# A change to a kernel

A Trainium2 kernel in Tile for eight cores. Each change is traced through the code before it is run; then its result is given, and at the end why.

## The inputs

From the reference program:

~~~python
kernel_name = 'mk_conv_preact_d1_conv_nchw128_r4_14a504'
_drawn_inputs = setup_float32
def setup_float32(seed: int=0):
    np.random.seed(seed)
    _w = jnp.asarray
    def _rec_inputs():
        import jax
        import jax.numpy as jnp
        _gk = jax.random.key(0)
        x = -0.0003957 + 1 * jax.random.normal(jax.random.fold_in(_gk, 1), (32, 32, 56, 56), jnp.float32)
        return x
    x = _rec_inputs()
    def _L0_conv_setup():
        import jax, jax.numpy as jnp
        import numpy as np
        DILATED_KS = (7, 7)
        SCALING = 1.0
        GROUPS = 1
        STRIDE = (1, 1)
        PADDING = (3, 3)
        def construct_kernel(weight, P):
            Hk, Wk = DILATED_KS
            lim_h, lim_w = (Hk // 2, Wk // 2)
            O, Cg, K = weight.shape
            ph = jnp.clip(P[0] * SCALING, -lim_h, lim_h) + lim_h
            pw = jnp.clip(P[1] * SCALING, -lim_w, lim_w) + lim_w
            ih = jnp.floor(ph).astype(jnp.int32)
            iw = jnp.floor(pw).astype(jnp.int32)
            rh = ph - ih
            rw = pw - iw
            cidx = jnp.broadcast_to(jnp.arange(Cg)[:, None], (Cg, K))
            kern = jnp.zeros((O, Cg, Hk, Wk), dtype=weight.dtype)
            corners = [(0, 0, (1 - rh) * (1 - rw)), (0, 1, (1 - rh) * rw), (1, 0, rh * (1 - rw)), (1, 1, rh * rw)]
            for di, dj, frac in corners:
                kern = kern.at[:, cidx, ih + di, iw + dj].add(weight * frac[None], mode='drop')
            return kern
        key = jax.random.key(0)
        k1, k2, k3, k4 = jax.random.split(key, 4)
        x = jax.random.normal(k1, (32, 32, 56, 56), dtype=jnp.float32)
        weight = jax.random.normal(k2, (32, 32, 9), dtype=jnp.float32) * 0.05
        P = jax.random.normal(k3, (2, 32, 9), dtype=jnp.float32)
        bias = jax.random.normal(k4, (32,), dtype=jnp.float32) * 0.05
        return {'x': x, 'weight': weight, 'P': P, 'bias': bias}
    _L0_conv_all = _L0_conv_setup()
    _L0_conv_in = {k: v for k, v in _L0_conv_all.items() if k in ('weight', 'P', 'bias')}
    del _L0_conv_all
    return {'x': x, 'L0_conv_weight': _L0_conv_in['weight'], 'L0_conv_P': _L0_conv_in['P'], 'L0_conv_bias': _L0_conv_in['bias']}
def setup_float32(seed=0):
    import zlib
    import numpy as np
    out = dict(_drawn_inputs(seed))
    spreads = {}
    factors = {}
    for name, (base, spread) in spreads.items():
        noise = np.random.default_rng([zlib.crc32(name.encode()), seed]).standard_normal(out[name].shape)
        drawn = base * np.exp(spread * noise) if base else spread * noise
        out[name] = jnp.asarray(drawn.astype(out[name].dtype))
    for name, factor in factors.items():
        out[name] = (out[name] * factor).astype(out[name].dtype)
    return out
def setup_inputs():
    return {k: jnp.asarray(v).astype(jnp.bfloat16) for k, v in setup_float32(0).items()}
~~~

## The kernel

This version passes the check below.

~~~python
import numpy as np
import ml_dtypes
import concourse.bass as bass
from concourse import mybir
from concourse.libnrt import (
    PhysicalAddress,
    get_dma_mask_from_physical,
    logical_to_physical_core_id,
)
BF = mybir.dt.bfloat16
F32 = mybir.dt.float32
ALU = mybir.AluOpType
ACT = mybir.ActivationFunctionType
ENG = mybir.EngineType
CH = [16, 16, 10, 8, 6]
H = W = 56
HW = H * W
PW = 62
NP = 31
EPS = 1e-5
def input_shard_spec():
    return {"x": (("core_a", "core_b", "hbm"), None, None, None)}
def _consts():
    cols = {}
    parts = []
    at = 0
    def put(name, a):
        nonlocal at
        cols[name] = (at, at + a.shape[1])
        at += a.shape[1]
        full = np.zeros((128, a.shape[1]), np.float32)
        full[: a.shape[0]] = a
        parts.append(full)
    i1 = np.eye(34, dtype=np.float32)
    i2 = i1.copy()
    i2[:32] *= 0.25
    put("i1", i1)
    put("i2", i2)
    p = np.arange(128)
    c = p % 32
    put("sel", (c[:, None] == np.arange(32)[None, :]).astype(np.float32))
    g = (p // 32) % 2
    tau = np.arange(64) // 32
    o = np.arange(64) % 32
    diag = c[:, None] == o[None, :]
    put("m0", (diag & (g[:, None] == 1) & (tau[None, :] == 1)).astype(np.float32))
    put("m1", (diag & (g[:, None] == 0) & (tau[None, :] == 0)).astype(np.float32))
    b = p // 32
    half = p // 64
    put("rel", ((b[:, None] // 2 == half[None, :]) & (c[:, None] == c[None, :])).astype(np.float32))
    put("par", (b[:, None] % 2 == np.arange(2)[None, :]).astype(np.float32))
    put("y", np.tile(np.arange(7, dtype=np.float32) - 3, (128, 1)))
    return np.concatenate(parts, axis=1).astype(ml_dtypes.bfloat16), cols
def kernel(tc, ins, outs):
    nc = tc.nc
    x, wgt, P, bias = ins["x"], ins["L0_conv_weight"], ins["L0_conv_P"], ins["L0_conv_bias"]
    out = outs[0]
    cnp, ccol = _consts()
    cdram = nc.inline_tensor(cnp, "ktable")
    starts = [sum(CH[:k]) for k in range(len(CH))]
    K = len(CH)
    with (
        tc.sbuf_pool(name="s", bufs=1) as sp,
        tc.psum_pool(name="pw", bufs=1) as pw,
        tc.psum_pool(name="pc", bufs=7) as pc,
    ):
        wp = sp.tile([34, 288], BF, name="wp")
        ct = sp.tile([128, cnp.shape[1]], BF, name="ct")
        xt = sp.tile([128, HW], BF, name="xt")
        bt = sp.tile([128, 1], BF, name="bt")
        nc.scalar.dma_start(out=wp[0:32, :], in_=wgt[:].rearrange("o c k -> o (c k)"))
        nc.scalar.dma_start(out=wp[32:34, :], in_=P[:].rearrange("o c k -> o (c k)"))
        nc.scalar.dma_start(out=ct[:], in_=cdram[:])
        xf = x[:].rearrange("b c h w -> (b c) (h w)")
        for q in range(4):
            nc.sync.dma_start(out=xt[:, q * 784 : (q + 1) * 784], in_=xf[:, q * 784 : (q + 1) * 784])
        for b in range(4):
            nc.scalar.dma_start(out=bt[32 * b : 32 * b + 32, :], in_=bias[:].rearrange("(o u) -> o u", u=1))
        def cc_(name, p0=0, p1=128):
            a, b = ccol[name]
            return ct[p0:p1, a:b]
        dummy = sp.tile([128, 1], F32, name="dummy")
        nc.vector.memset(dummy[:], 1.0)
        nc.scalar.activation(dummy[:], dummy[:], ACT.Sqrt)
        epst = sp.tile([128, 1], F32, name="epst")
        nc.vector.memset(epst[:], EPS)
        xh = sp.tile([128, 2, NP, PW], BF, name="xh")
        nc.gpsimd.memset(xh[:].rearrange("p b r w -> p (b r w)").bitcast(F32), 0.0)
        zero = sp.tile([128, 224], BF, name="zero")
        nc.gpsimd.memset(zero[:], 0.0)
        wt = pw.tile([128, 3, 34], F32, name="wt")
        wv = wp[:].rearrange("p (c k) -> p k c", k=9)
        for s in range(3):
            for q in range(4):
                nc.tensor.matmul(wt[32 * q : 32 * q + 32, s, :], wv[:, min(4 * s + q, 8), :], cc_("i2" if s == 2 else "i1", 0, 34),
                                 start=True, stop=True, tile_position=(0, 32 * q))
        pcl = sp.tile([128, 3, 2], F32, name="pcl")
        nc.vector.tensor_scalar(pcl[:], wt[:, :, 32:34], -3.0, 3.0, ALU.max, ALU.min)
        hat = sp.tile([128, 6, 7], F32, name="hat")
        pcv = pcl[:].rearrange("p s d -> p (s d)")
        nc.vector.tensor_tensor(
            hat[:],
            pcv.unsqueeze(2).to_broadcast([128, 6, 7]),
            cc_("y").unsqueeze(1).to_broadcast([128, 6, 7]),
            ALU.subtract,
        )
        up = sp.tile([128, 6, 7], F32, name="up")
        nc.vector.tensor_scalar(up[:], hat[:], -1.0, 1.0, ALU.mult, ALU.add)
        nc.vector.scalar_tensor_tensor(up[:], hat[:], 1.0, up[:], ALU.add, ALU.min)
        hv = up[:].rearrange("p (s d) y -> p s d y", d=2)
        T = sp.tile([128, 3, 7, 32], BF, name="T")
        hyE = sp.tile([128, 3, 7, 32], BF, name="hyE")
        prod = sp.tile([128, 3, 7, 7, 32], BF, name="prod")
        for s in range(3):
            nc.scalar.activation(hyE[:, s], hv[:, s, 0, :].unsqueeze(2).to_broadcast([128, 7, 32]), ACT.Relu)
            nc.vector.scalar_tensor_tensor(
                T[:, s],
                hv[:, s, 1, :].unsqueeze(2).to_broadcast([128, 7, 32]),
                0.0,
                wt[:, s, 0:32].unsqueeze(1).to_broadcast([128, 7, 32]),
                ALU.max,
                ALU.mult,
            )
        for s in range(3):
            eng = nc.gpsimd if s == 2 else nc.vector
            eng.tensor_tensor(
                prod[:, s],
                T[:, s].unsqueeze(1).to_broadcast([128, 7, 7, 32]),
                hyE[:, s].unsqueeze(2).to_broadcast([128, 7, 7, 32]),
                ALU.mult,
            )
        wfull = sp.tile([128, 4, 7, 2, 32], BF, name="wfull")
        for a in range(4):
            wps = pc.tile([128, 512], F32, name="wps", tag="c")
            for tau in range(2):
                n = 2 * a + tau
                dst = lambda q: wps[32 * q : 32 * q + 32, 224 * tau : 224 * tau + 224]
                for s in range(3):
                    for q in range(4):
                        y = n - 1 + q % 2
                        if 0 <= y < 7:
                            nc.tensor.matmul(dst(q), cc_("sel"), prod[:, s, y].rearrange("p x o -> p (x o)"),
                                             start=s == 0, stop=s == 2, tile_position=(0, 32 * q))
                        elif s == 0:
                            nc.tensor.matmul(dst(q), cc_("sel"), zero[:], start=True, stop=True, tile_position=(0, 32 * q))
            src = wps[:, 0:448].rearrange("p (t x o) -> p x t o", t=2, x=7)
            if a % 2 == 0:
                nc.vector.tensor_copy(wfull[:, a], src)
            else:
                nc.scalar.copy(wfull[:, a], src)
        st = sp.tile([128, 8, 6], F32, name="st")
        for k in range(8):
            nc.vector.bn_stats(st[:, k, :], xt[:, 392 * k : 392 * k + 392])
        mv = sp.tile([128, 2], F32, name="mv")
        nc.vector.bn_aggr(mv[:], st[:].rearrange("p a b -> p (a b)"))
        std = sp.tile([128, 1], F32, name="std")
        nc.scalar.activation(std[:], mv[:, 1:2], ACT.Sqrt, bias=epst[:, 0:1])
        rstd = sp.tile([128, 1], F32, name="rstd")
        nc.vector.reciprocal(rstd[:], std[:])
        nmr = sp.tile([128, 1], F32, name="nmr")
        nc.vector.tensor_scalar(nmr[:], mv[:, 0:1], rstd[:, 0:1], -1.0, ALU.mult, ALU.mult)
        bm = sp.tile([128, 1], F32, name="bm")
        nc.vector.tensor_tensor(bm[:], mv[:, 0:1], bt[:], ALU.add)
        sdm = sp.tile([128, 2], BF, name="sdm")
        nc.vector.tensor_scalar(sdm[:], cc_("par"), std[:, 0:1], None, ALU.mult)
        rel = pw.tile([128, 2], F32, name="rel", tag="wt")
        nc.tensor.matmul(rel[:], cc_("rel"), sdm[:], start=True, stop=True)
        sIJ = sp.tile([128, 2], F32, name="sIJ")
        nc.vector.tensor_copy(sIJ[:], rel[:])
        wc = sp.tile([128, 2, 2, 64], BF, name="wc")
        for J in range(2):
            for e in range(2):
                nc.vector.scalar_tensor_tensor(
                    wc[:, J, e], cc_(f"m{e}"), sIJ[:, J : J + 1],
                    wfull[:, 1 + e, 3].rearrange("p t o -> p (t o)"), ALU.mult, ALU.add)
        xr = xt[:].rearrange("p (m g w) -> p m g w", g=2, w=W)
        splits = [(0, 10), (10, 28)]
        for m0, m1 in splits:
            for b in range(4):
                I, bp = b // 2, b % 2
                for g in range(2):
                    src = xr[32 * b : 32 * b + 32, m0:m1, 1 - g, :]
                    off = 2 if g == 0 else 1
                    p0 = 64 * I + 32 * g
                    dst = xh[p0 : p0 + 32, bp, m0 + off : m1 + off, 3:59]
                    ps = slice(32 * b, 32 * b + 32)
                    k = 2 * b + g
                    if k in (1, 4):
                        nc.scalar.activation(dst, src, ACT.Identity, bias=nmr[ps, 0:1], scale=rstd[ps, 0:1])
                    elif k == 6:
                        nc.gpsimd.tensor_scalar(dst, src, rstd[ps, 0:1], nmr[ps, 0:1], ALU.mult, ALU.add)
                    else:
                        nc.vector.tensor_scalar(dst, src, rstd[ps, 0:1], nmr[ps, 0:1], ALU.mult, ALU.add)
        order = [(a, dx) for a in range(4) for dx in range(7) if not (dx == 3 and a in (1, 2))] + [(1, 3), (2, 3)]
        osb, rv = [], []
        for k, n in enumerate(CH):
            R0, npair = starts[k] // 2, n // 2
            N = npair * W
            ps2 = [pc.tile([128, 512], F32, name=f"cv{I}", tag="c") for I in range(2)]
            for i, (a, dx) in enumerate(order):
                for I in range(2):
                    for J in range(2):
                        if dx == 3 and a in (1, 2):
                            lhsT = wc[64 * I : 64 * I + 64, J, a - 1, :]
                        else:
                            lhsT = wfull[64 * I : 64 * I + 64, a, dx].rearrange("p t o -> p (t o)")
                        rhs = xh[64 * I : 64 * I + 64, J, R0 + a : R0 + a + npair, dx : dx + W]
                        nc.tensor.matmul(
                            ps2[I][64 * J : 64 * J + 64, 0:N].rearrange("p (r w) -> p r w", w=W), lhsT, rhs,
                            start=i == 0, stop=i == len(order) - 1, tile_position=(64 * I, 64 * J))
            ok = sp.tile([128, n * W], BF, name=f"osb{k}")
            ov = ok[:].rearrange("p (r t w) -> p r t w", t=2, w=W)
            for J in range(2):
                for I in range(2):
                    b = 2 * I + J
                    for tau in range(2):
                        src = ps2[I][64 * J + 32 * tau : 64 * J + 32 * tau + 32, 0:N].rearrange("p (r w) -> p r w", w=W)
                        dst = ov[32 * b : 32 * b + 32, :, 1 - tau, :]
                        sc = bm[32 * b : 32 * b + 32, 0:1]
                        if I == 0:
                            nc.vector.tensor_scalar(dst, src, sc, None, ALU.add)
                        else:
                            nc.scalar.activation(dst, src, ACT.Identity, bias=sc, scale=1.0)
            osb.append(ok)
            rv.append(sp.tile([128, 7, n * W], BF, name=f"rv{k}"))
        of = out[:].rearrange("b c h w -> (b c) (h w)")
        orr = out[:].rearrange("(r b) c h w -> (b c) r (h w)", b=4)
        with tc.collective(replica_groups=[list(range(8))], shared_outs=[r[:] for r in rv], sems=K) as cc:
            for arm in tc.SwitchCoreId([ENG.Pool, ENG.SP], n=512):
                rank = arm.logical % 8
                root = arm.logical - rank
                me = arm.pa.phys
                phys = lambda lg: logical_to_physical_core_id(lg, arm.node_id_4, trn_type="TRN2")
                if rank != 0:
                    dst = phys(root)
                    pa = PhysicalAddress.from_phys(dst, node_id=arm.node_id_4)
                    mask = get_dma_mask_from_physical(me, dst)
                    for k in range(K):
                        cc.remote_dma(rv[k][:, rank - 1], osb[k][:], remote_sem=cc.sems[k],
                                      pid=pa.pnc, routing_id=pa.rid, dma_engine_mask=mask)
                else:
                    cc.wait_entry_barrier(synchronizes=[r[:] for r in rv])
                    tot = sum(bin(get_dma_mask_from_physical(phys(root + r), me)).count("1") for r in range(1, 8))
                    for k in range(K):
                        cc.wait_inc(cc.sems[k], tot, acquire=[rv[k][:]])
                    for k, n in enumerate(CH):
                        a, b = starts[k] * W, (starts[k] + n) * W
                        nc.sync.dma_start(out=of[0:128, a:b], in_=osb[k][:])
                        nc.sync.dma_start(out=orr[:, 1:8, a:b], in_=rv[k][:])
~~~

## The check

Each version is built for the chip and then run in the instruction-level simulator with its race detector on. The run must end, and the outputs must be finite and agree with the reference within bounds. A version can fail by a data race, a semaphore race, a deadlock, NaN or inf, wrong values, a read of memory that it has not written, or a refusal by the build. The simulator fills memory that was never written with NaN and refuses most reads of bytes that still belong to an earlier tile. Tile gives a tile its slot at its first write; tiles of one tag take their slots in the order in which the code first writes them, while other ready work may be reordered; a deadlock over slots is found when the kernel is built.

## Change 1, to the kernel above

~~~diff
--- before.py
+++ after.py
@@ -12,7 +12,9 @@
 ALU = mybir.AluOpType
 ACT = mybir.ActivationFunctionType
 ENG = mybir.EngineType
-CH = [16, 16, 10, 8, 6]
+CH = [8, 8, 10, 12, 12, 6]
+NA = 12 * 56
+WARM0, WARM1 = 12, 6
 H = W = 56
 HW = H * W
 PW = 62
@@ -36,6 +38,7 @@
     i2[:32] *= 0.25
     put("i1", i1)
     put("i2", i2)
+    put("y", np.tile(np.arange(7, dtype=np.float32) - 3, (128, 1)))
     p = np.arange(128)
     c = p % 32
     put("sel", (c[:, None] == np.arange(32)[None, :]).astype(np.float32))
@@ -49,7 +52,6 @@
     half = p // 64
     put("rel", ((b[:, None] // 2 == half[None, :]) & (c[:, None] == c[None, :])).astype(np.float32))
     put("par", (b[:, None] % 2 == np.arange(2)[None, :]).astype(np.float32))
-    put("y", np.tile(np.arange(7, dtype=np.float32) - 3, (128, 1)))
     return np.concatenate(parts, axis=1).astype(ml_dtypes.bfloat16), cols
 def kernel(tc, ins, outs):
     nc = tc.nc
@@ -64,140 +66,171 @@
         tc.psum_pool(name="pw", bufs=1) as pw,
         tc.psum_pool(name="pc", bufs=7) as pc,
     ):
+      with tc.manual_schedule(engines={ENG.PE, ENG.DVE, ENG.Activation, ENG.Pool, ENG.SP}):
         wp = sp.tile([34, 288], BF, name="wp")
         ct = sp.tile([128, cnp.shape[1]], BF, name="ct")
         xt = sp.tile([128, HW], BF, name="xt")
         bt = sp.tile([128, 1], BF, name="bt")
+        xf = x[:].rearrange("b c h w -> (b c) (h w)")
+        edges = [0, 12, 24, 40, 56]
+        for q in range(4):
+            u, v = edges[q] * W, edges[q + 1] * W
+            nc.sync.dma_start(out=xt[:, u:v], in_=xf[:, u:v])
         nc.scalar.dma_start(out=wp[0:32, :], in_=wgt[:].rearrange("o c k -> o (c k)"))
         nc.scalar.dma_start(out=wp[32:34, :], in_=P[:].rearrange("o c k -> o (c k)"))
-        nc.scalar.dma_start(out=ct[:], in_=cdram[:])
-        xf = x[:].rearrange("b c h w -> (b c) (h w)")
-        for q in range(4):
-            nc.sync.dma_start(out=xt[:, q * 784 : (q + 1) * 784], in_=xf[:, q * 784 : (q + 1) * 784])
+        nc.gpsimd.dma_start(out=ct[:], in_=cdram[:])
         for b in range(4):
-            nc.scalar.dma_start(out=bt[32 * b : 32 * b + 32, :], in_=bias[:].rearrange("(o u) -> o u", u=1))
+            nc.sync.dma_start(out=bt[32 * b : 32 * b + 32, :], in_=bias[:].rearrange("(o u) -> o u", u=1))
         def cc_(name, p0=0, p1=128):
-            a, b = ccol[name]
-            return ct[p0:p1, a:b]
+            u, v = ccol[name]
+            return ct[p0:p1, u:v]
+        warm = sp.tile([128, 352], BF, name="warm")
+        nc.vector.memset(warm[:], 0.0)
         dummy = sp.tile([128, 1], F32, name="dummy")
         nc.vector.memset(dummy[:], 1.0)
-        nc.scalar.activation(dummy[:], dummy[:], ACT.Sqrt)
         epst = sp.tile([128, 1], F32, name="epst")
         nc.vector.memset(epst[:], EPS)
+        nc.scalar.activation(dummy[:], dummy[:], ACT.Sqrt)
+        st = sp.tile([128, 30], F32, name="st")
+        nc.vector.memset(st[:, 24:25], float(NA))
+        nc.vector.memset(st[:, 27:28], float(NA))
         xh = sp.tile([128, 2, NP, PW], BF, name="xh")
         nc.gpsimd.memset(xh[:].rearrange("p b r w -> p (b r w)").bitcast(F32), 0.0)
-        zero = sp.tile([128, 224], BF, name="zero")
-        nc.gpsimd.memset(zero[:], 0.0)
+        wps = [pc.tile([128, 512], F32, name=f"wps{a}", tag="c") for a in range(4)]
+        def keep_warm(n):
+            for _ in range(n):
+                nc.tensor.matmul(wps[3][:, 0:224], warm[:, 224:352], warm[:, 0:224], start=True, stop=True)
+        keep_warm(WARM0)
         wt = pw.tile([128, 3, 34], F32, name="wt")
         wv = wp[:].rearrange("p (c k) -> p k c", k=9)
         for s in range(3):
             for q in range(4):
                 nc.tensor.matmul(wt[32 * q : 32 * q + 32, s, :], wv[:, min(4 * s + q, 8), :], cc_("i2" if s == 2 else "i1", 0, 34),
                                  start=True, stop=True, tile_position=(0, 32 * q))
+        keep_warm(WARM1)
         pcl = sp.tile([128, 3, 2], F32, name="pcl")
         nc.vector.tensor_scalar(pcl[:], wt[:, :, 32:34], -3.0, 3.0, ALU.max, ALU.min)
         hat = sp.tile([128, 6, 7], F32, name="hat")
-        pcv = pcl[:].rearrange("p s d -> p (s d)")
         nc.vector.tensor_tensor(
             hat[:],
-            pcv.unsqueeze(2).to_broadcast([128, 6, 7]),
+            pcl[:].rearrange("p s d -> p (s d)").unsqueeze(2).to_broadcast([128, 6, 7]),
             cc_("y").unsqueeze(1).to_broadcast([128, 6, 7]),
             ALU.subtract,
         )
         up = sp.tile([128, 6, 7], F32, name="up")
         nc.vector.tensor_scalar(up[:], hat[:], -1.0, 1.0, ALU.mult, ALU.add)
-        nc.vector.scalar_tensor_tensor(up[:], hat[:], 1.0, up[:], ALU.add, ALU.min)
-        hv = up[:].rearrange("p (s d) y -> p s d y", d=2)
-        T = sp.tile([128, 3, 7, 32], BF, name="T")
-        hyE = sp.tile([128, 3, 7, 32], BF, name="hyE")
-        prod = sp.tile([128, 3, 7, 7, 32], BF, name="prod")
+        hm = sp.tile([128, 6, 7], F32, name="hm")
+        nc.vector.scalar_tensor_tensor(hm[:], hat[:], 1.0, up[:], ALU.add, ALU.min)
+        hv = hm[:].rearrange("p (s d) y -> p s d y", d=2)
+        T = sp.tile([128, 3, 224], BF, name="T")
+        hy = sp.tile([128, 3, 7], F32, name="hy")
+        SY = sp.tile([128, 3, 7, 32], BF, name="SY")
+        nc.gpsimd.tensor_scalar(hy[:], hv[:, :, 0, :], 0.0, None, ALU.max)
         for s in range(3):
-            nc.scalar.activation(hyE[:, s], hv[:, s, 0, :].unsqueeze(2).to_broadcast([128, 7, 32]), ACT.Relu)
+            nc.gpsimd.tensor_tensor(
+                SY[:, s],
+                hy[:, s].unsqueeze(2).to_broadcast([128, 7, 32]),
+                cc_("sel").unsqueeze(1).to_broadcast([128, 7, 32]),
+                ALU.mult,
+            )
             nc.vector.scalar_tensor_tensor(
-                T[:, s],
+                T[:, s].rearrange("p (x o) -> p x o", x=7),
                 hv[:, s, 1, :].unsqueeze(2).to_broadcast([128, 7, 32]),
                 0.0,
                 wt[:, s, 0:32].unsqueeze(1).to_broadcast([128, 7, 32]),
                 ALU.max,
                 ALU.mult,
             )
-        for s in range(3):
-            eng = nc.gpsimd if s == 2 else nc.vector
-            eng.tensor_tensor(
-                prod[:, s],
-                T[:, s].unsqueeze(1).to_broadcast([128, 7, 7, 32]),
-                hyE[:, s].unsqueeze(2).to_broadcast([128, 7, 7, 32]),
-                ALU.mult,
-            )
         wfull = sp.tile([128, 4, 7, 2, 32], BF, name="wfull")
         for a in range(4):
-            wps = pc.tile([128, 512], F32, name="wps", tag="c")
             for tau in range(2):
                 n = 2 * a + tau
-                dst = lambda q: wps[32 * q : 32 * q + 32, 224 * tau : 224 * tau + 224]
                 for s in range(3):
                     for q in range(4):
                         y = n - 1 + q % 2
+                        dst = wps[a][32 * q : 32 * q + 32, 224 * tau : 224 * tau + 224]
                         if 0 <= y < 7:
-                            nc.tensor.matmul(dst(q), cc_("sel"), prod[:, s, y].rearrange("p x o -> p (x o)"),
-                                             start=s == 0, stop=s == 2, tile_position=(0, 32 * q))
+                            nc.tensor.matmul(dst, SY[:, s, y], T[:, s], start=s == 0, stop=s == 2, tile_position=(0, 32 * q))
                         elif s == 0:
-                            nc.tensor.matmul(dst(q), cc_("sel"), zero[:], start=True, stop=True, tile_position=(0, 32 * q))
-            src = wps[:, 0:448].rearrange("p (t x o) -> p x t o", t=2, x=7)
-            if a % 2 == 0:
-                nc.vector.tensor_copy(wfull[:, a], src)
+                            nc.tensor.matmul(dst, SY[:, s, 0], warm[:, 0:224], start=True, stop=True, tile_position=(0, 32 * q))
+        def put_w(eng, a):
+            src = wps[a][:, 0:448].rearrange("p (t x o) -> p x t o", t=2, x=7)
+            if eng is nc.scalar:
+                eng.copy(wfull[:, a], src)
             else:
-                nc.scalar.copy(wfull[:, a], src)
-        st = sp.tile([128, 8, 6], F32, name="st")
-        for k in range(8):
-            nc.vector.bn_stats(st[:, k, :], xt[:, 392 * k : 392 * k + 392])
+                eng.tensor_copy(wfull[:, a], src)
+        acc = sp.tile([128, 2, 2], F32, name="acc")
+        junk = sp.tile([128, NA], BF, name="junk")
+        for q in range(2):
+            src = xt[:, NA * q : NA * q + NA]
+            nc.scalar.activation(junk[:], src, ACT.Identity, bias=xt[:, 0:1], scale=-1.0, accum_out=acc[:, 0, q : q + 1])
+            nc.scalar.activation(junk[:], src, ACT.Square, bias=xt[:, 0:1], scale=-1.0, accum_out=acc[:, 1, q : q + 1])
+        sv = st[:, 24:30].rearrange("p (q k) -> p q k", k=3)
+        sq = sp.tile([128, 2], F32, name="sq")
+        xz = sp.tile([128, 1], F32, name="xz")
+        nc.gpsimd.tensor_copy(xz[:], xt[:, 0:1])
+        nc.gpsimd.tensor_scalar(sv[:, :, 1], acc[:, 0, :], -1.0 / NA, xz[:, 0:1], ALU.mult, ALU.add)
+        nc.gpsimd.tensor_tensor(sq[:], acc[:, 0, :], acc[:, 0, :], ALU.mult)
+        nc.gpsimd.tensor_scalar(sq[:], sq[:], -1.0 / NA, None, ALU.mult)
+        nc.gpsimd.tensor_tensor(sv[:, :, 2], sq[:], acc[:, 1, :], ALU.add)
+        for k in range(4):
+            nc.vector.bn_stats(st[:, 6 * k : 6 * k + 6], xt[:, 2 * NA + 448 * k : 2 * NA + 448 * k + 448])
         mv = sp.tile([128, 2], F32, name="mv")
-        nc.vector.bn_aggr(mv[:], st[:].rearrange("p a b -> p (a b)"))
+        nc.vector.bn_aggr(mv[:], st[:])
+        put_w(nc.scalar, 0)
         std = sp.tile([128, 1], F32, name="std")
         nc.scalar.activation(std[:], mv[:, 1:2], ACT.Sqrt, bias=epst[:, 0:1])
         rstd = sp.tile([128, 1], F32, name="rstd")
         nc.vector.reciprocal(rstd[:], std[:])
         nmr = sp.tile([128, 1], F32, name="nmr")
-        nc.vector.tensor_scalar(nmr[:], mv[:, 0:1], rstd[:, 0:1], -1.0, ALU.mult, ALU.mult)
+        nc.vector.scalar_tensor_tensor(nmr[:], mv[:, 0:1], -1.0, rstd[:], ALU.mult, ALU.mult)
+        xr = xt[:].rearrange("p (m g w) -> p m g w", g=2, w=W)
+        def norm(eng, b, g, m0, m1):
+            I, bp = b // 2, b % 2
+            src = xr[32 * b : 32 * b + 32, m0:m1, 1 - g, :]
+            off = 2 if g == 0 else 1
+            p0 = 64 * I + 32 * g
+            dst = xh[p0 : p0 + 32, bp, m0 + off : m1 + off, 3:59]
+            ps = slice(32 * b, 32 * b + 32)
+            if eng is nc.scalar:
+                eng.activation(dst, src, ACT.Identity, bias=nmr[ps, 0:1], scale=rstd[ps, 0:1])
+            else:
+                eng.tensor_scalar(dst, src, mv[ps, 0:1], rstd[ps, 0:1], ALU.subtract, ALU.mult)
+        def norm_range(m0, m1, plan):
+            k = 0
+            for b in range(4):
+                for g in range(2):
+                    norm({"v": nc.vector, "s": nc.scalar, "p": nc.gpsimd}[plan[k]], b, g, m0, m1)
+                    k += 1
+        norm_range(0, 7, "vspvvvsv")
+        sdm = sp.tile([128, 2], BF, name="sdm")
+        nc.gpsimd.tensor_scalar(sdm[:], cc_("par"), std[:, 0:1], None, ALU.mult)
         bm = sp.tile([128, 1], F32, name="bm")
-        nc.vector.tensor_tensor(bm[:], mv[:, 0:1], bt[:], ALU.add)
-        sdm = sp.tile([128, 2], BF, name="sdm")
-        nc.vector.tensor_scalar(sdm[:], cc_("par"), std[:, 0:1], None, ALU.mult)
+        nc.gpsimd.tensor_tensor(bm[:], mv[:, 0:1], bt[:], ALU.add)
+        put_w(nc.scalar, 1)
+        put_w(nc.vector, 2)
+        put_w(nc.scalar, 3)
         rel = pw.tile([128, 2], F32, name="rel", tag="wt")
-        nc.tensor.matmul(rel[:], cc_("rel"), sdm[:], start=True, stop=True)
         sIJ = sp.tile([128, 2], F32, name="sIJ")
-        nc.vector.tensor_copy(sIJ[:], rel[:])
         wc = sp.tile([128, 2, 2, 64], BF, name="wc")
-        for J in range(2):
-            for e in range(2):
-                nc.vector.scalar_tensor_tensor(
-                    wc[:, J, e], cc_(f"m{e}"), sIJ[:, J : J + 1],
-                    wfull[:, 1 + e, 3].rearrange("p t o -> p (t o)"), ALU.mult, ALU.add)
-        xr = xt[:].rearrange("p (m g w) -> p m g w", g=2, w=W)
-        splits = [(0, 10), (10, 28)]
-        for m0, m1 in splits:
-            for b in range(4):
-                I, bp = b // 2, b % 2
-                for g in range(2):
-                    src = xr[32 * b : 32 * b + 32, m0:m1, 1 - g, :]
-                    off = 2 if g == 0 else 1
-                    p0 = 64 * I + 32 * g
-                    dst = xh[p0 : p0 + 32, bp, m0 + off : m1 + off, 3:59]
-                    ps = slice(32 * b, 32 * b + 32)
-                    k = 2 * b + g
-                    if k in (1, 4):
-                        nc.scalar.activation(dst, src, ACT.Identity, bias=nmr[ps, 0:1], scale=rstd[ps, 0:1])
-                    elif k == 6:
-                        nc.gpsimd.tensor_scalar(dst, src, rstd[ps, 0:1], nmr[ps, 0:1], ALU.mult, ALU.add)
-                    else:
-                        nc.vector.tensor_scalar(dst, src, rstd[ps, 0:1], nmr[ps, 0:1], ALU.mult, ALU.add)
         order = [(a, dx) for a in range(4) for dx in range(7) if not (dx == 3 and a in (1, 2))] + [(1, 3), (2, 3)]
-        osb, rv = [], []
-        for k, n in enumerate(CH):
+        osb, rvn, rvf = [], [], []
+        def residual_taps():
+            nc.vector.tensor_copy(sIJ[:], rel[:])
+            for J in range(2):
+                for e in range(2):
+                    nc.vector.scalar_tensor_tensor(
+                        wc[:, J, e], cc_(f"m{e}"), sIJ[:, J : J + 1],
+                        wfull[:, 1 + e, 3].rearrange("p t o -> p (t o)"), ALU.mult, ALU.add)
+        def conv(k):
+            n = CH[k]
             R0, npair = starts[k] // 2, n // 2
             N = npair * W
             ps2 = [pc.tile([128, 512], F32, name=f"cv{I}", tag="c") for I in range(2)]
             for i, (a, dx) in enumerate(order):
+                if k == 0 and i == 4:
+                    nc.tensor.matmul(rel[:], cc_("rel"), sdm[:], start=True, stop=True)
+                    residual_taps()
                 for I in range(2):
                     for J in range(2):
                         if dx == 3 and a in (1, 2):
@@ -208,6 +241,10 @@
                         nc.tensor.matmul(
                             ps2[I][64 * J : 64 * J + 64, 0:N].rearrange("p (r w) -> p r w", w=W), lhsT, rhs,
                             start=i == 0, stop=i == len(order) - 1, tile_position=(64 * I, 64 * J))
+            return ps2
+        def evac(k, ps2):
+            n = CH[k]
+            N = n // 2 * W
             ok = sp.tile([128, n * W], BF, name=f"osb{k}")
             ov = ok[:].rearrange("p (r t w) -> p r t w", t=2, w=W)
             for J in range(2):
@@ -222,10 +259,18 @@
                         else:
                             nc.scalar.activation(dst, src, ACT.Identity, bias=sc, scale=1.0)
             osb.append(ok)
-            rv.append(sp.tile([128, 7, n * W], BF, name=f"rv{k}"))
+            rvn.append(sp.tile([128, 3, n * W], BF, name=f"rvn{k}"))
+            rvf.append(sp.tile([128, 4, n * W], BF, name=f"rvf{k}"))
+        for k in range(K):
+            ps2 = conv(k)
+            if k == 0:
+                norm_range(7, 17, "vspvvspv")
+                norm_range(17, 28, "vspvvspv")
+            evac(k, ps2)
         of = out[:].rearrange("b c h w -> (b c) (h w)")
         orr = out[:].rearrange("(r b) c h w -> (b c) r (h w)", b=4)
-        with tc.collective(replica_groups=[list(range(8))], shared_outs=[r[:] for r in rv], sems=K) as cc:
+        allrv = [r[:] for r in rvn + rvf]
+        with tc.collective(replica_groups=[list(range(8))], shared_outs=allrv, sems=2 * K) as cc:
             for arm in tc.SwitchCoreId([ENG.Pool, ENG.SP], n=512):
                 rank = arm.logical % 8
                 root = arm.logical - rank
@@ -236,14 +281,17 @@
                     pa = PhysicalAddress.from_phys(dst, node_id=arm.node_id_4)
                     mask = get_dma_mask_from_physical(me, dst)
                     for k in range(K):
-                        cc.remote_dma(rv[k][:, rank - 1], osb[k][:], remote_sem=cc.sems[k],
+                        slot = rvn[k][:, rank - 1] if rank < 4 else rvf[k][:, rank - 4]
+                        cc.remote_dma(slot, osb[k][:], remote_sem=cc.sems[2 * k + (rank >= 4)],
                                       pid=pa.pnc, routing_id=pa.rid, dma_engine_mask=mask)
                 else:
-                    cc.wait_entry_barrier(synchronizes=[r[:] for r in rv])
-                    tot = sum(bin(get_dma_mask_from_physical(phys(root + r), me)).count("1") for r in range(1, 8))
+                    cc.wait_entry_barrier(synchronizes=allrv)
+                    cnt = lambda rs: sum(bin(get_dma_mask_from_physical(phys(root + r), me)).count("1") for r in rs)
                     for k in range(K):
-                        cc.wait_inc(cc.sems[k], tot, acquire=[rv[k][:]])
+                        cc.wait_inc(cc.sems[2 * k], cnt(range(1, 4)), acquire=[rvn[k][:]])
+                        cc.wait_inc(cc.sems[2 * k + 1], cnt(range(4, 8)), acquire=[rvf[k][:]])
                     for k, n in enumerate(CH):
                         a, b = starts[k] * W, (starts[k] + n) * W
                         nc.sync.dma_start(out=of[0:128, a:b], in_=osb[k][:])
-                        nc.sync.dma_start(out=orr[:, 1:8, a:b], in_=rv[k][:])
+                        nc.sync.dma_start(out=orr[:, 1:4, a:b], in_=rvn[k][:])
+                        nc.sync.dma_start(out=orr[:, 4:8, a:b], in_=rvf[k][:])
~~~

### Trace

1. Hunks in order.
- `CH` becomes six chunks; `NA`, `WARM0`, `WARM1` are new.
- `y` moves inside the constant table.
- `manual_schedule` wraps the body. The DMAs change queue and `xt` edges, and `ct` loads from gpsimd.
- `warm`, a 30-column `st` and a list of four `wps` tiles (tag "c") are new; `zero` goes.
- `hm`, `hy` and `SY` replace `hyE` and `prod`.
- Part of the statistics goes to ScalarE and Pool (`acc`, `junk`, `sq`, `xz`).
- Normalisation is split in three ranges, and `rel` and the tap fixes move inside conv 0.
- `rv` splits into `rvn` and `rvf`, with 12 semaphores.

2. Chunks. 8+8+10+12+12+6 = 56. Starts are 0, 8, 16, 26, 38, 50, all even. The widest N is 6·56 = 336 fp32, 1344 bytes, inside one 2 KiB bank. The last chunk has R0=25, npair=3, and reads `xh` rows 25..30 of 31.

3. Constant table. `put` records each column range itself, so lookups follow the move. `sel` now starts at column 34+34+7 = 75, an odd bf16 column. The Trainium skill's SBUF page requires alignment to the element size only, so 2 bytes suffices. `rel`, at 75+32+64+64 = 235, is legal in the same way.

4. Does any read come before its write in the emitted order? The edges 0, 12, 24, 40, 56 cover all of `xt`. `warm` is memset before `keep_warm`: lhsT is `warm[:, 224:352]` (128 columns) and rhs 224 columns, within 352. `ct` arrives by DMA before the `wt` matmuls and `cc_("sel")`, and `bt` before `bm`. All are ordinary tile accesses, so dependencies are tracked.

5. Kernel synthesis. Previously `sel` was stationary and `prod` moving. Now `SY[:, s, y]` is [128,32], holding hy[p]·(p%32==c), and `T[:, s]` is [128,224]. The product sums hy·T over the same p. At a=0, tau=0, n=0: q even gives y=-1, so one zero matmul with `warm[:, 0:224]`, start and stop; q odd gives y=0, s=0..2. At a=1, tau=1, n=3: y=2 and 3. At a=3, tau=1, n=7: q even y=6, q odd y=7 and zero. Every one of the 448 columns read by `put_w` is written in all four quadrants. Each tau group finishes before the next start in its bank and quadrant, so cleared bits harm nothing.

6. Can the warm-up leave junk in `wps[3]`? It writes 0·0 there; later real matmuls start with `start=s == 0` and overwrite. The same engine writes both, and the PSUM page has matmul writes landing in issue order. No residue remains.

7. Are the new Pool operands legal? `hy` reads `hm`, `SY` reads `hy` and `ct`, and the statistics read `acc`, `xz`, `xt`, all SBUF. `T` and `pcl`, which read PSUM `wt`, stay on VectorE. `put_w` uses only ScalarE and VectorE.

8. Statistics. ScalarE covers columns 0..671 and 672..1343; `bn_stats` takes 1344+448k, ending at 1344+1792 = 3136. `acc[:,0,q]` = Σ(x0−x), so mean = x0 − acc/672, exactly the `-1.0 / NA` and `xz` expression. `acc[:,1,q] − acc0²/672` is the centred sum of squares. `st` columns 24 and 27 hold 672, 25/28 the means, 26/29 the sums; 0..23 come from four six-column records. So 30 columns form ten triples. The third entry of a triple must be count times variance for this to match; the skill does not state the record, but the layout is consistent with weights taken per triple, and a sum of squares scales with count as merging needs.

9. Does `accum_out` need `acc` initialised? The activation-table page has the accumulator output as the fp32 sum along the free dim held in the engine's accumulator; the four columns are each written once. No memory read of `acc` precedes them on the printed lines. The bias `xt[:, 0:1]` is bf16; that page says pointer operands and bf16 or fp32 operands work, though a stricter builder check cannot be excluded here.

10. Normalisation. The plans have eight letters each. Vector and Pool compute (x−mean)·rstd; ScalarE computes x·rstd+nmr with nmr=−mean·rstd, the same value. Ranges 0–7, 7–17, 17–28 cover 28. Does conv 0 read rows not yet written? It reads rows 0..6; range 0–7 fills rows 2..8 (g=0) and 1..7 (g=1), and the remaining border rows are memset zeros. Conv 1 reads 4..10, emitted after both later ranges. Conv 0 therefore sees complete data.

11. Do in-order queues cycle? PE at `i == 4` waits for `sdm` on Pool, whose preceding Pool work is norm 0–7, depending on `mv` and `rstd`. DVE then waits at `sIJ` for `rel`; PE reaches `rel` after four taps needing only `wfull[:, 0]` and range 0–7, both emitted earlier. `wc` is read last in `order`, after `residual_taps` on DVE. DVE then runs ranges 7–28 and evacuation. No back edge. `rel` reuses the `wt` slot after `pcl` and `T`, earlier on DVE.

12. Slots of "c", seven. First writes run wps3, wps0, wps1, wps2, then cv 0 (six used), then conv 1 takes the seventh and one of the four `wps` slots. `put_w` 3 is emitted before conv 0. Conv 2 takes two more `wps` slots, conv 3 the last one and that of a cv 0 tile, whose `evac` is already emitted. No cycle over slots.

13. Collective. Ranks 1..3 write `rvn[k][:, 0..2]` on semaphore 2k, ranks 4..7 `rvf[k][:, 0..3]` on 2k+1. The waits total the masks of exactly ranges 1..3 and 4..7, and each semaphore serves one wait. At k=5 the indices are 10 and 11 of 12. Output slices 1:4 and 4:8 match. Receive storage is 7·3136·2 bytes as before, and `prod` is gone.

14. Nothing found fails. The riskiest accesses are the hand-made `st` triples from `accum_out`, closed by the algebra of step 8 and the column cover, and conv 0 ahead of later normalisation, closed by rows 0..6 lying inside what range 0–7 supplies. The residual doubt is a builder rule on the bf16 bias. The forecast is a pass.

Verdict before the run: it passes the check (chance of passing: 80 in 100).

### Result

The version passed the check.

## Why change 1 passed

A near version read memory that it had not written, or went out of bounds:

~~~text
concourse.bass_interp.WorkerFailure: Worker process crashed during simulation: 1 (exit code 1), 2 (exit code 1), 3 (exit code 1), 4 (exit code 1), 5 (exit code 1), 6 (exit code 1), 7 (exit code 1), 8 (exit code 1)
Worker 1 raised RuntimeError: Attempt to read data for sbuf tensor wc_317 (id: 34) accessed memory that's uninitialized
(The other workers' errors are in this exception's `raised`, and on stderr.)
~~~

From that version to this one:

~~~diff
--- before.py
+++ after.py
@@ -216,4 +216,11 @@
         order = [(a, dx) for a in range(4) for dx in range(7) if not (dx == 3 and a in (1, 2))] + [(1, 3), (2, 3)]
         osb, rvn, rvf = [], [], []
+        def residual_taps():
+            nc.vector.tensor_copy(sIJ[:], rel[:])
+            for J in range(2):
+                for e in range(2):
+                    nc.vector.scalar_tensor_tensor(
+                        wc[:, J, e], cc_(f"m{e}"), sIJ[:, J : J + 1],
+                        wfull[:, 1 + e, 3].rearrange("p t o -> p (t o)"), ALU.mult, ALU.add)
         def conv(k):
             n = CH[k]
@@ -224,4 +231,5 @@
                 if k == 0 and i == 4:
                     nc.tensor.matmul(rel[:], cc_("rel"), sdm[:], start=True, stop=True)
+                    residual_taps()
                 for I in range(2):
                     for J in range(2):
@@ -257,10 +265,4 @@
             ps2 = conv(k)
             if k == 0:
-                nc.vector.tensor_copy(sIJ[:], rel[:])
-                for J in range(2):
-                    for e in range(2):
-                        nc.vector.scalar_tensor_tensor(
-                            wc[:, J, e], cc_(f"m{e}"), sIJ[:, J : J + 1],
-                            wfull[:, 1 + e, 3].rearrange("p t o -> p (t o)"), ALU.mult, ALU.add)
                 norm_range(7, 17, "vspvvspv")
                 norm_range(17, 28, "vspvvspv")
~~~

The place most easily broken is the order of writing and reading `wc`. In `conv`, `order` has 28 taps, with (1, 3) and (2, 3) moved to the end, so only i = 26 and 27 of conv 0 take `wc[64 * I : 64 * I + 64, J, a - 1, :]` as stationary operand. In this version `residual_taps()` is called at `if k == 0 and i == 4:`, directly after the `rel` matmul. The copy to `sIJ` and the four `wc` writes are therefore emitted ahead of the first `wc` read, and Tile can make those matmuls wait for them.

The near version issued only the `rel` matmul at i = 4 and left the `sIJ` and `wc` writes to the `if k == 0:` block after `ps2 = conv(k)`. Its matmuls at i = 26 and 27 came first in code order, so no earlier write existed for them to depend on. Its message names `wc_317` as "uninitialized", which fits exactly those reads.

The deciding rule comes from the code's emission order and the message: a read depends only on a write already traced. Calling the helper inside the tap loop does not stall the first taps, since (0, 0) to (0, 3) use `wfull[:, 0]`, and `wc` is wanted 22 taps later. The later normalisation ranges keep their place after `conv(0)`, where they fill only rows 8 and above, beyond rows 0 to 6 that it reads.

On a chip. No chip run of this version is shown, and a pass in the simulator leaves that open.

The trace in hindsight. The forecast was right. Step 11 decided it: "`wc` is read last in `order`, after `residual_taps` on DVE", with no cycle between PE, Pool and DVE. Step 10 closes the similar risk on `xh`. Step 14 ranks the statistics and `xh` as riskiest and leaves out `wc`, the tile the near version broke on.

Step 8 rested on an inference about the `bn_stats` record, and step 9 left open whether a builder check would refuse the bf16 bias; the pass settles both for this checker. Step 12 leaves open in which order the `wps` slots are reused, which no printed line states; the pass shows only that no slot deadlock arose.

To carry over. When an operand's preparation is moved into or past a loop that reads it, find the first iteration that reads it and check that the writes are emitted before that iteration in code order, not merely near it.
